# A change to a kernel

A Trainium2 kernel in raw Bass. Each change is traced through the code before it is run; then its result is given, and at the end why.

## The inputs

From the reference program:

~~~python
kernel_name = 'mk_cond_resid_d2_seqx_r2_80887e'
_drawn_inputs = setup_inputs
def setup_inputs(seed: int=0):
    np.random.seed(seed)
    _w = jnp.asarray
    def _rec_inputs():
        import jax
        import jax.numpy as jnp
        _rk = jax.random.key(seed)
        x = 0.5 + 0.2887 * jax.random.normal(jax.random.fold_in(_rk, 1), (2, 2048, 512), jnp.float32)
        _lenS = 2048 - jax.random.randint(jax.random.fold_in(_rk, 7), (2,), 0, max(1, 2048 // 4) + 1, jnp.int32)
        _lenS2 = 2048 - jax.random.randint(jax.random.fold_in(_rk, 8), (2,), 0, max(1, 2048 // 4) + 1, jnp.int32)
        condB_zX = jax.random.uniform(jax.random.fold_in(_rk, 11), (2,), jnp.float32, 0.0, 0.983423)
        condB_zY = jax.random.uniform(jax.random.fold_in(_rk, 12), (2,), jnp.float32, 0.0, 0.979075)
        condB_zR = jax.random.uniform(jax.random.fold_in(_rk, 13), (2,), jnp.float32, 0.0, 0.9968)
        itok_B_0_2 = jax.random.randint(jax.random.fold_in(_rk, 14), (2,), 0, 3, jnp.int32)
        return (x, condB_zX, condB_zY, condB_zR, itok_B_0_2)
    x, condB_zX, condB_zY, condB_zR, itok_B_0_2 = _rec_inputs()
    def _L0_cond_setup():
        import jax, jax.numpy as jnp
        import numpy as np
        key = jax.random.key(seed)
        k1, k2, k3, k4 = jax.random.split(key, 4)
        B, H, W = (64, 512, 512)
        return {'y': jax.random.uniform(k1, (B, H, W), dtype=jnp.float32), 'zX': jax.random.uniform(k2, (B, 1), dtype=jnp.float32), 'zY': jax.random.uniform(k3, (B, 1), dtype=jnp.float32), 'zR': jax.random.uniform(k4, (B, 1), dtype=jnp.float32), 'dx': 1, 'dy': 1}
    _L0_cond_all = _L0_cond_setup()
    _L0_cond_in = {k: v for k, v in _L0_cond_all.items() if k in ()}
    del _L0_cond_all
    def _L1_cond_setup():
        import jax, jax.numpy as jnp
        import numpy as np
        NEG_INF = -1e+30
        key = jax.random.key(seed)
        k1, k2, k3, k4, k5 = jax.random.split(key, 5)
        B, S, D, A = (16, 512, 512, 128)
        hidden = jax.random.normal(k1, (B, S, D), dtype=jnp.float32)
        W1 = jax.random.normal(k2, (D, A), dtype=jnp.float32) / np.sqrt(D)
        b1 = jax.random.normal(k3, (A,), dtype=jnp.float32) * 0.01
        v = jax.random.normal(k4, (A,), dtype=jnp.float32) / np.sqrt(A)
        prompt_type_ids = jax.random.randint(k5, (B,), 0, 3, dtype=jnp.int32)
        return {'hidden': hidden, 'W1': W1, 'b1': b1, 'v': v, 'prompt_type_ids': prompt_type_ids}
    _L1_cond_all = _L1_cond_setup()
    _L1_cond_in = {k: v for k, v in _L1_cond_all.items() if k in ('W1', 'b1', 'v')}
    del _L1_cond_all
    return {'x': x, 'condB_zX': condB_zX, 'condB_zY': condB_zY, 'condB_zR': condB_zR, 'itok_B_0_2': itok_B_0_2, 'L1_cond_W1': _L1_cond_in['W1'], 'L1_cond_b1': _L1_cond_in['b1'], 'L1_cond_v': _L1_cond_in['v']}
def setup_inputs(seed=0):
    import zlib
    import numpy as np
    out = dict(_drawn_inputs(seed))
    spreads = {}
    factors = {}
    for name, (base, spread) in spreads.items():
        noise = np.random.default_rng([zlib.crc32(name.encode()), seed]).standard_normal(out[name].shape)
        drawn = base * np.exp(spread * noise) if base else spread * noise
        out[name] = jnp.asarray(drawn.astype(out[name].dtype))
    for name, factor in factors.items():
        out[name] = (out[name] * factor).astype(out[name].dtype)
    return out
~~~

## The kernel

This version passes the check below. Parts that the changes do not touch are left out, as marked.

~~~python
from contextlib import ExitStack
import concourse.bass as bass
from concourse import mybir
NB = 2
S = 2048
D = 512
A = 128
P = 128
DC = D // P
R = P - 2
KG = 8
GB = 4
FULL = 2 * KG
REST = S - FULL * R
HALF = P // 2
PAIRS = NB * KG + 1
LAST = NB * FULL
TILES = LAST + 1
BIG = 1.0e30
V_MAX = 20.0
CLAMP = 80.0
XS = 4
OS = 6
ORDER = (0, 2, 1, 3)
ASIDE = (3, 5, 6, 7, 9, 10, 11, 13, 14, 15)
def build(nc, x, zX, zY, zR, itok, W1, b1, v, out):
    f32, i32 = mybir.dt.float32, mybir.dt.int32
    ALU, ACT = mybir.AluOpType, mybir.ActivationFunctionType
    ctx = ExitStack()
    with ctx:
        def sb(name, shape, dt=f32):
            return ctx.enter_context(nc.sbuf_tensor(name, shape, dt))
        def pb(name, shape):
            return ctx.enter_context(nc.psum_tensor(name, shape, f32))
        def sem(name):
            return ctx.enter_context(nc.semaphore(name))
        X1 = sb("X1", [P, TILES, D])
        xin = sb("xin", [P, XS, 2, D])
        XT = sb("XT", [P, S])[:, :]
        lr = sb("lr", [P, 3, 2, D])
        sq = sb("sq", [P, 3, 2, D])
        x1T = sb("x1T", [P, 2, DC, GB * P])
        outs = sb("outs", [P, OS, D])
# ... lines 44 to 47 left out
        ident = sb("ident", [P, P])
        offd = sb("offd", [P, P])
        tri = sb("tri", [P, 3, P])
        maskT = sb("maskT", [P, 2, P])
        triC = sb("triC", [P, 2, P])
        onesC = sb("onesC", [P, 3, P])
        scl = sb("scl", [P, 2])
        bia = sb("bia", [P, 2])
        W1s = sb("W1s", [P, DC, A])
        vb = sb("vb", [A, 2])
        zrow = sb("zrow", [1, 3, NB])
        vabs = sb("vabs", [A, 1])
        z = sb("z", [P, 3, 3])
        cdia = sb("cdia", [P, 3])
        nzR = sb("nzR", [P, 3])
# ... lines 63 to 88 left out
        near = ab[:, 0:2, :].rearrange("p s (q h d) -> p s q h d", q=2, h=2)
# ... lines 90 to 93 left out
        xps = pb("xps", [P, 2, D])
        tps = pb("tps", [P, 2, D])
        U = pb("U", [P, 2, D])
        hps = pb("hps", [P, D])
        sps = pb("sps", [P, D])
        LC, LN = 64, 128
        unit = hTz[0:1, :]
        rows = M4[0:1, 1, 0:2, :]
        zall, col, total, tall = sps[:, 256:262], U[:, 1, 0:2], sps[:, 264:265], sps[:, 265:267]
        s_x = [[sem(f"s_x_slot{k}_{h}") for h in range(2)] for k in range(XS)]
        s_small = sem("s_small")
        s_ti = sem("s_ti")
        s_w = sem("s_w")
        s_rows = sem("s_rows")
        s_zall = sem("s_zall")
        s_col = sem("s_col")
        s_vb = sem("s_vb")
        s_tf = sem("s_tf")
        s_tok = sem("s_tok")
        s_set = sem("s_set")
        s_z = sem("s_z")
        s_one = sem("s_one")
        s_con = sem("s_con")
        s_pat = sem("s_pat")
        s_msk = sem("s_msk")
        s_pool = sem("s_pool")
        s_tri = sem("s_tri")
        s_vabs = sem("s_vabs")
        s_v1 = sem("s_v1")
        s_bia = sem("s_bia")
        s_fast = sem("s_fast")
        s_sq = sem("s_sq")
        s_lr = sem("s_lr")
        s_A = sem("s_A")
        s_near = [sem(f"s_near_slot{k}") for k in range(2)]
        s_u = sem("s_u")
        s_ux = sem("s_ux")
        s_ud = sem("s_ud")
        s_sqd = sem("s_sqd")
        s_vert = sem("s_vert")
        s_ev = sem("s_ev")
        s_T = sem("s_T")
        s_xT = sem("s_xT")
        s_h = sem("s_h")
        s_hT = sem("s_hT")
        s_hz = sem("s_hz")
# ... lines 140 to 151 left out
        s_o = sem("s_o")
        s_store = [sem(f"s_store{k}") for k in range(OS)]
# ... lines 154 to 160 left out
        def tiles_of(p):
            return (2 * p,) if p == PAIRS - 1 else (2 * p, 2 * p + 1)
        def kind(p):
            return 2 if p == PAIRS - 1 else p % 2
        def group(k):
            return tuple(range(GB * k, GB * k + GB))
        def in_order(j):
            return LAST if j == LAST else GB * (j // GB) + ORDER[j % GB]
        def place(i):
            k, b = divmod(i, GB)
            return b // 2, R * (2 * k + b % 2)
        def bank(j):
            if j < LAST - 2:
                return U[:, j % 2, :]
            return tps[:, 0, :] if j == LAST else xps[:, j % 2, :]
        def carried(j):
            i = in_order(j)
            n, r = place(i)
            if r == R * (FULL - 1):
                return HALF * n, LAST
            return 0, i + 1 if i % 2 == 0 else i + GB - 1
        def aside(p):
            return sum(q <= p for q in ASIDE)
        def inside(p):
            return p + 1 - aside(p)
        def home(p):
            return U if p in (1, 3) else xps
        def gone(p):
            return {1: 0, 2: 1, 3: 2, 4: 3}.get(p, p)
        def loads_of(p, h):
            if p == PAIRS - 1:
                return 4 if h == 0 else 0
            return 3 if p < NB and h == 0 else 1
        def loaded(p, h):
            return 16 * sum(loads_of(q, h) for q in range(p % XS, p + 1, XS))
        def near_loaded(p):
            return 16 * sum(5 if q < NB else 4 for q in ASIDE if q <= p and (aside(q) - aside(p)) % 2 == 0)
        def stored(q):
            return 16 * (len(range(q, TILES, OS)) + (1 if LAST % OS == q else 0))
        @block.sync
        def _(sp):
            def load(p):
                to = xin[:, p % XS, :, :]
                if p >= XS:
                    q = p - XS
                    sp.wait_ge(s_lr, q + 1)
                    if q in ASIDE:
                        sp.wait_ge(s_ux, aside(q))
                    else:
                        sp.wait_ge(s_sq, inside(q))
                        sp.wait_ge(s_A, inside(q))
                if p == PAIRS - 1:
                    for n in range(NB):
                        at = HALF * n
                        sp.dma_start(to[at:at + REST + 1, 0, :], x[n, S - REST - 1:S, :]).then_inc(s_x[p % XS][0], 16)
                        sp.dma_start(to[at + REST + 1:at + REST + 2, 0, :], x[n, S - 2:S - 1, :]).then_inc(s_x[p % XS][0], 16)
                    return
                for h, i in enumerate(tiles_of(p)):
                    n, r = place(i)
                    if r == 0:
                        sp.dma_start(to[2:P, h, :], x[n, 1:P - 1, :]).then_inc(s_x[p % XS][h], 16)
                        sp.dma_start(to[0:1, h, :], x[n, 1:2, :]).then_inc(s_x[p % XS][h], 16)
                        sp.dma_start(to[1:2, h, :], x[n, 0:1, :]).then_inc(s_x[p % XS][h], 16)
                    else:
                        sp.dma_start(to[:, h, :], x[n, r - 1:r - 1 + P, :]).then_inc(s_x[p % XS][h], 16)
                if p in ASIDE:
                    m = aside(p)
                    if m > 2:
                        sp.wait_ge(s_ud, m - 2)
                    for h, i in enumerate(tiles_of(p)):
                        n, r = place(i)
                        for q in range(2):
                            at = r - 2 + 2 * q
                            sp.dma_start(near[:, m % 2, q, h, :], x[n, at:at + P, :]).then_inc(s_near[m % 2], 16)
            def store(j):
                i = in_order(j)
                src = outs[:, j % OS, :]
                sp.wait_ge(s_o, j + 1)
                if i == LAST:
                    for n in range(NB):
                        at = HALF * n + 1
                        sp.dma_start(out[n, S - REST:S, :], src[at:at + REST, :]).then_inc(s_store[j % OS], 16)
                else:
                    n, r = place(i)
                    sp.dma_start(out[n, r:r + R, :], src[1:R + 1, :]).then_inc(s_store[j % OS], 16)
            load(0)
            load(1)
            load(2)
            sp.dma_start(W1s[:, :, :], W1.rearrange("(p c) a -> p c a", c=DC)).then_inc(s_w, 16)
            for p in range(3, 2 * XS - 1):
                load(p)
            for k in range(KG):
                j = GB * (k - 1)
                for h in range(2):
                    if 2 * k + 2 * XS - 1 + h < PAIRS:
                        load(2 * k + 2 * XS - 1 + h)
                    if k >= 1:
                        store(j + 2 * h)
                        store(j + 2 * h + 1)
            for j in range(GB * (KG - 1), LAST):
                store(j)
            store(LAST)
            for q in range(OS):
                sp.wait_ge(s_store[q], stored(q))
        def x_there(eng, p, h):
            eng.wait_ge(s_x[p % XS][h], loaded(p, h))
        @block.scalar
        def _(act):
            for q, zz in enumerate((zX, zY, zR)):
                act.dma_start(zrow[:, q, :], zz.rearrange("(o n) -> o n", o=1)).then_inc(s_small, 16)
            act.dma_start(rows[:, 0, :], v.rearrange("(o a) -> o a", o=1)).then_inc(s_rows, 16)
            act.dma_start(rows[:, 1, :], b1.rearrange("(o a) -> o a", o=1)).then_inc(s_rows, 16)
            act.dma_start(ti[:, :], itok.rearrange("(o n) -> o n", o=1)).then_inc(s_ti, 16)
            act.wait_ge(s_one, 1)
            nc.scalar.activation(spare[:, :], one[:, :], ACT.Exp)
            def squared(p):
                w = len(tiles_of(p))
                for h in range(w):
                    x_there(act, p, h)
                if p >= 3:
                    act.wait_ge(s_ev, p - 2)
                nc.scalar.activation(sq[:, p % 3, 0:w, :], xin[:, p % XS, 0:w, :], ACT.Square).then_inc(s_sq, 1)
            def factor_of_x(p):
                n = kind(p)
                for h in range(2):
                    x_there(act, p, h)
                act.wait_ge(s_ev, gone(p))
                act.wait_ge(s_tri, 2)
                nc.scalar.activation(home(p)[:, :, :], xin[:, p % XS, :, :], ACT.Identity,
                                     bias=cdia[:, n:n + 1], scale=nzR[:, n:n + 1]).then_inc(s_u, 1)
            def keep_x1T(i):
                k = i // GB
                b = i - GB * k
                act.wait_ge(s_T, i + 1)
                if k >= 2:
                    act.wait_ge(s_h, k)
                nc.scalar.activation(x1T[:, k % 2, :, b * P:(b + 1) * P],
                                     tps[:, i % 2, :].rearrange("p (c t) -> p c t", c=DC), ACT.Copy).then_inc(s_xT, 1)
            def tanh(k):
                act.wait_ge(s_h, k + 2)
                if k >= 1:
                    act.wait_ge(s_s, k)
                if k == 0:
                    act.wait_ge(s_vb, 1)
                nc.scalar.activation(hT[:, :], hps[:, :], ACT.Tanh, bias=vb[:, 1:2]).then_inc(s_hT, 1)
            def tanh_last():
                act.wait_ge(s_hz, 1)
                nc.scalar.activation(hTz[:, :], xps[:, 0, 0:P], ACT.Tanh, bias=vb[:, 1:2]).then_inc(s_hzT, 1)
            def exp(k):
                i = GB * k
                act.wait_ge(s_s, k + 1)
                if k == 0:
                    act.wait_ge(s_bia, 2)
                nc.scalar.activation(e[:, i:i + GB], sps[:, i:i + GB], ACT.Exp,
                                     bias=bia[:, 0:1], scale=scl[:, 0:1]).then_inc(s_e, 1)
            def exp_last():
                act.wait_ge(s_s, KG)
                nc.scalar.activation(e[:, LAST:TILES], sps[:, LAST:TILES], ACT.Exp,
                                     bias=bia[:, 1:2], scale=scl[:, 1:2]).then_inc(s_e, 1)
            def weights(k):
                act.wait_ge(s_e, k + 1)
                if k >= 2:
                    act.wait_ge(s_U, GB * (k - 1))
                if k == 0:
                    act.wait_ge(s_msk, 2)
                for m in range(GB):
                    i = in_order(GB * k + m)
                    nc.scalar.activation(M4[:, k % 2, i - GB * k, :], maskT[:, 0, :], ACT.Copy, scale=e[:, i:i + 1]).then_inc(s_M, 1)
            def weights_last():
                act.wait_ge(s_e, KG + 1)
                nc.scalar.activation(Mz[:, :], maskT[:, 1, :], ACT.Copy, scale=e[:, LAST:TILES]).then_inc(s_M, 1)
            def carry(j):
                at, to = carried(j)
                act.wait_ge(s_U, j + 1)
                act.wait_ge(s_T, to + 1)
                nc.scalar.activation(X1[at:at + 1, to, :], bank(j)[0:1, :], ACT.Copy).then_inc(s_cz, 1)
            def columns():
                act.wait_ge(s_col, 1)
                nc.scalar.activation(vb[:, :], col, ACT.Copy).then_inc(s_vb, 1)
                nc.scalar.activation(vabs[:, :], col[:, 0:1], ACT.Abs).then_inc(s_vabs, 1)
                act.wait_ge(s_ti, 16)
                nc.scalar.activation(tfrow[:, :], ti[:, :], ACT.Copy).then_inc(s_tf, 1)
            columns()
            squared(0)
            squared(1)
            squared(2)
            for i in (0, 1):
                keep_x1T(i)
            factor_of_x(3)
            for i in (2, 3):
                keep_x1T(i)
            squared(4)
            for k in range(KG):
# ... lines 354 to 381 left out
                    carry(j + 2)
                    carry(j + 3)
                weights(k)
            weights_last()
            for j in range(GB * (KG - 1), LAST):
                carry(j)
            act.wait_ge(s_fast, 1)
            short = act.value_load(fasti[0:1, 0:1])
            with act.If(short == 0):
                for n in range(NB):
                    act.wait_ge(s_arg[n], 1)
                    nc.scalar.activation(ab[:, :, :], ab[:, :, :], ACT.Exp).then_inc(s_exp[n], 1)
                    for q, w in enumerate((w0, w1, w2)):
                        act.wait_ge(s_arg[n], 2)
                        nc.scalar.activation(w, w, ACT.Exp).then_inc(s_exp[n], 1)
                    for q in range(OS):
                        act.wait_ge(s_store[q], stored(q))
                    for c in range(DC):
                        act.wait_ge(s_nat[n], c + 1)
# ... lines 401 to 404 left out
                        at = HALF * n + 1
                        act.dma_start(out[n, S - REST:S, cols], natm[at:at + REST, :]).then_inc(s_gst[n], 16)
                    act.wait_ge(s_gst[n], 48 * DC)
            with act.Else():
                act.nop()
        @block.gpsimd
        def _(pool):
            seq = [0]
            def link(ins):
                seq[0] += 1
                ins.then_inc(s_pool, 1)
                pool.wait_ge(s_pool, seq[0])
            def left_right(p):
                w = len(tiles_of(p))
                src, to = xin[:, p % XS, 0:w, :], lr[:, p % 3, 0:w, :]
                for h in range(w):
                    x_there(pool, p, h)
                if p >= 3:
                    pool.wait_ge(s_ev, p - 2)
                pool.tensor_tensor(to[:, :, 0:D:D - 1], src[:, :, 1:D - 1:D - 3], src[:, :, 1:D - 1:D - 3], ALU.add)
                pool.tensor_tensor(to[:, :, 1:D - 1], src[:, :, 0:D - 2], src[:, :, 2:D], ALU.add).then_inc(s_lr, 1)
            def above_below(p):
                m = aside(p)
                pool.wait_ge(s_near[m % 2], near_loaded(p))
                pool.wait_ge(s_ev, p - 2)
                pool.tensor_tensor(sq[:, p % 3, :, :], near[:, m % 2, 0, :, :], near[:, m % 2, 1, :, :], ALU.add).then_inc(s_ud, 1)
            def local(p):
                left_right(p)
                if p in ASIDE:
                    above_below(p)
            pool.memset(one[:, :], 1.0).then_inc(s_one, 1)
            pool.memset(unit, 1.0).then_inc(s_one, 1)
            link(pool.memset(scl[:, 0:1], 1.0))
            link(pool.affine_select(out=scl[:, 0:1], in_=scl[:, 0:1], compare_op=ALU.is_ge, fill=0.0, base=R,
# ... lines 439 to 447 left out
            for side in (1, -1):
                link(pool.affine_select(out=offd[:, :], in_=offd[:, :], compare_op=ALU.not_equal, fill=1.0, base=side,
                                        pattern=[[-1, P]], channel_multiplier=1))
            pool.nop().then_inc(s_con, 1)
            pool.wait_ge(s_set, 3)
            for q in range(2):
# ... lines 454 to 460 left out
            link(pool.memset(maskT[0:1, 0, 0:1], 1.0))
            pool.nop().then_inc(s_msk, 1)
            def sums(k):
                for h in range(2):
                    pool.wait_ge(s_e, k + 1)
                    pool.wait_ge(s_cs, 2 * k + h + 1)
                    q = 2 * k + h
                    pool.tensor_tensor(cs[:, :, q + 1], cs[:, :, q], e[:, GB * k + h:GB * k + h + 3:2], ALU.add).then_inc(s_cs, 1)
            for p in range(5):
                local(p)
            for k in range(KG):
                if 2 * k + 5 < PAIRS:
                    local(2 * k + 5)
                sums(k)
                if 2 * k + 6 < PAIRS:
                    local(2 * k + 6)
        @block.vector
        def _(dve):
            vec = nc.vector
            def chain(s):
                seq = [0]
                def link(ins):
                    seq[0] += 1
                    ins.then_inc(s, 1)
                    dve.wait_ge(s, seq[0])
                return link
            link = chain(s_dve)
            glink = [chain(s) for s in s_dg]
            def settings():
                vec.memset(ident[:, :], 0.0).then_inc(s_set, 1)
                vec.memset(offd[:, :], 0.0).then_inc(s_set, 1)
                vec.memset(maskT[:, :, :], 1.0).then_inc(s_set, 1)
                link(vec.memset(scl[:, 1:2], 0.0))
                for n in range(NB):
                    link(vec.memset(scl[HALF * n:HALF * n + REST, 1:2], 1.0))
                    link(vec.memset(scl[HALF * n:HALF * n + 1, 1:2], 0.0))
                    link(vec.memset(scl[HALF * n + REST:HALF * n + REST + 1, 1:2], 1.0))
                link(vec.memset(onesC[:, :, :], 0.0))
                vec.memset(cs[:, :, 0:1], 0.0).then_inc(s_cs, 1)
                dve.wait_ge(s_pat, 1)
                for q, (a, b) in enumerate(((1, P), (1, HALF), (HALF + 1, P))):
                    link(vec.tensor_copy(onesC[:, q, a:b], scl[:, 0:1].to_broadcast([P, b - a])))
                link(vec.tensor_copy(cnt[:, :], cnti[:, :]))
                link(vec.tensor_copy(cnt[HALF:P, FULL:FULL + 1], cnt[HALF:P, FULL + 1:FULL + 2]))
                vec.memset(cnt[0:1, :], 1.0).then_inc(s_msk, 1)
            def constants():
                dve.wait_ge(s_zall, 1)
                each = zall.rearrange("p (q n) -> p q n", n=NB)
                for n in range(NB):
                    half = slice(HALF * n, HALF * (n + 1))
                    link(vec.tensor_copy(z[half, :, 2:3], each[half, :, n:n + 1]))
                link(vec.tensor_copy(z[:, :, 0:2], each))
                vec.tensor_scalar(nzR[:, :], z[:, 2, :], -1.0, None, ALU.mult).then_inc(s_z, 1)
                link(vec.tensor_tensor(cdia[:, :], z[:, 0, :], z[:, 1, :], ALU.add))
                link(vec.scalar_tensor_tensor(out=cdia[:, :], in0=cdia[:, :], scalar=-2.0, in1=z[:, 2, :], op0=ALU.mult, op1=ALU.add))
                link(vec.tensor_scalar(cdia[:, :], cdia[:, :], 1.0, None, ALU.add))
                dve.wait_ge(s_con, 1)
            def tridiagonal(n):
                by = U[:, 0, n * P:(n + 1) * P]
                link(vec.tensor_scalar(by, ident[:, :], cdia[:, n:n + 1], None, ALU.mult))
                vec.scalar_tensor_tensor(out=tri[:, n, :], in0=offd[:, :], scalar=z[:, 1, n:n + 1], in1=by,
                                         op0=ALU.mult, op1=ALU.add).then_inc(s_tri, 1)
            def evict(p):
                w, n, to = len(tiles_of(p)), kind(p), home(p)[:, 0:len(tiles_of(p)), :]
                if p in ASIDE:
                    m = aside(p)
                    dve.wait_ge(s_u, m)
                    vec.tensor_tensor(to, to, xin[:, p % XS, :, :], ALU.mult).then_inc(s_ux, 1)
                    dve.wait_ge(s_ux, m)
                    dve.wait_ge(s_ud, m)
                    vec.scalar_tensor_tensor(out=to, in0=sq[:, p % 3, :, :], scalar=z[:, 1, n:n + 1], in1=to,
                                             op0=ALU.mult, op1=ALU.add).then_inc(s_vert, 1)
                    dve.wait_ge(s_vert, m)
                else:
                    m = inside(p)
                    dve.wait_ge(s_A, m)
                    dve.wait_ge(s_sq, m)
                    vec.scalar_tensor_tensor(out=to, in0=sq[:, p % 3, 0:w, :], scalar=nzR[:, n:n + 1], in1=to,
                                             op0=ALU.mult, op1=ALU.add).then_inc(s_sqd, 1)
                    dve.wait_ge(s_sqd, m)
                dve.wait_ge(s_lr, p + 1)
                vec.scalar_tensor_tensor(out=X1[:, 2 * p:2 * p + w, :], in0=lr[:, p % 3, 0:w, :], scalar=z[:, 0, n:n + 1], in1=to,
                                         op0=ALU.mult, op1=ALU.add).then_inc(s_ev, 1)
            def biases():
                dve.wait_ge(s_v1, 1)
                for q in range(2):
                    vec.tensor_scalar(bia[:, q:q + 1], total, scl[:, q:q + 1], -1.0, ALU.mult, ALU.mult).then_inc(s_bia, 1)
            def decision():
                vec.tensor_copy(tf[:, :], tall).then_inc(s_tok, 1)
                link(vec.tensor_scalar(f[:, 0:1], tall[:, 0:1], 0.0, None, ALU.is_equal))
                link(vec.tensor_scalar(f[:, 1:2], tall[:, 1:2], 0.0, f[:, 0:1], ALU.is_equal, ALU.mult))
                vec.tensor_scalar(fasti[:, :], total, V_MAX, f[:, 1:2], ALU.is_le, ALU.mult).then_inc(s_fast, 1)
            def types():
                dve.wait_ge(s_tok, 1)
# ... lines 555 to 565 left out
            def first_carries():
                for n in range(NB):
                    i = 2 * n
                    dve.wait_ge(s_T, i + 1)
                    vec.memset(X1[0:1, i, :], 0.0).then_inc(s_c, 1)
            def factors(k):
                i = GB * k
                dve.wait_ge(s_L, k + 1)
                if k == KG - 1:
                    dve.wait_ge(s_Lz, 1)
                count = cnt[:, 2 * k:2 * k + 2].rearrange("p (o h) -> p o h", o=1).to_broadcast([P, NB, 2])
                vec.tensor_tensor(sps[:, LN + i:LN + i + GB].rearrange("p (n h) -> p n h", n=NB),
                                  sps[:, LC + i:LC + i + GB].rearrange("p (n h) -> p n h", n=NB), count, ALU.mult).then_inc(s_lc, 1)
                dve.wait_ge(s_lc, k + 1)
                vec.reciprocal(fac[:, i:i + GB], sps[:, LN + i:LN + i + GB]).then_inc(s_f, 1)
            def factors_last():
                dve.wait_ge(s_Lz, 1)
                vec.tensor_tensor(sps[:, LN + LAST:LN + TILES], sps[:, LC + LAST:LC + TILES], cnt[:, FULL:FULL + 1], ALU.mult).then_inc(s_lc, 1)
                dve.wait_ge(s_lc, KG + 1)
                vec.reciprocal(fac[:, LAST:TILES], sps[:, LN + LAST:LN + TILES]).then_inc(s_f, 1)
            def output(j):
                i = in_order(j)
                dve.wait_ge(s_U, j + 1)
                dve.wait_ge(s_f, j // GB + 1)
                if j >= OS:
                    dve.wait_ge(s_store[j % OS], 16 * (j // OS))
                if j < LAST:
                    dve.wait_ge(s_cz, j + 1)
                vec.scalar_tensor_tensor(out=outs[:, j % OS, :], in0=bank(j), scalar=fac[:, i:i + 1], in1=X1[:, i, :],
                                         op0=ALU.mult, op1=ALU.add).then_inc(s_o, 1)
            def middle(j):
                output(j)
                output(j + 1)
            def ending():
                middle(GB * (KG - 2))
                middle(GB * (KG - 2) + 2)
                factors(KG - 1)
                factors_last()
                for j in range(GB * (KG - 1), TILES):
                    output(j)
            settings()
            constants()
            tridiagonal(0)
            tridiagonal(1)
            biases()
            decision()
            for p in range(4):
                evict(p)
            for k in range(KG - 1):
                j = GB * (k - 1)
                if k >= 1:
                    middle(j)
                evict(2 * k + 4)
# ... lines 619 to 626 left out
            def general(n):
                lk = glink[n]
                a_f, b_f, a_b, b_b = (ab[:, q, :] for q in range(4))
                def turned(to, full, rest):
                    for h in range(2):
                        lk(vec.transpose(tb[:, :, :], full(h)))
# ... lines 633 to 646 left out
                def score_columns(h):
                    lk(vec.tensor_copy(wide, col[:, :, 2 * n + h:2 * n + h + 1].to_broadcast([P, KG, P])))
                    return wide
# ... lines 650 to 690 left out
                for c in range(DC):
# ... lines 692 to 717 left out
                        for b in range(2):
                            at = HALF * n + 32 * b
                            lk(vec.tensor_copy(natm[at:at + 32, 32 * q:32 * q + 32], tbm[32 * q:32 * q + 32, 32 * b:32 * b + 32]))
                    half = slice(HALF * n, HALF * (n + 1))
                    lk(vec.tensor_tensor(natm[half, :], natm[half, :], X1[half, LAST, cols], ALU.add))
                    vec.nop().then_inc(s_nat[n], 1)
            dve.wait_ge(s_fast, 1)
            short = dve.value_load(fasti[0:1, 0:1])
            with dve.If(short == 0):
                ending()
                types()
                for n in range(NB):
                    general(n)
            with dve.Else():
                ending()
        @block.tensor
        def _(pe):
            mm = nc.tensor.matmul
            def stencil(p):
                n = kind(p)
                pe.wait_ge(s_tri, 1 if p == 0 else max(n + 1, 2))
                if gone(p) >= 1:
                    pe.wait_ge(s_ev, gone(p))
                for h, i in enumerate(tiles_of(p)):
                    x_there(pe, p, h)
                    last = mm(home(p)[:, h, :], tri[:, n, :], xin[:, p % XS, h, :], start=True, stop=True)
                last.then_inc(s_A, 1)
            def turn(i):
                pe.wait_ge(s_ev, i // 2 + 1)
                if i >= 2:
                    pe.wait_ge(s_xT, i - 1)
                for c in range(DC):
                    last = nc.tensor.transpose(tps[:, i % 2, c * P:(c + 1) * P], X1[:, i, c:D:DC], ident[:, :])
                last.then_inc(s_T, 1)
            def w1_product(k, part=slice(0, GB * P)):
                pe.wait_ge(s_xT, GB * k + part.stop // P)
                if k >= 1:
                    pe.wait_ge(s_hT, k)
                else:
                    pe.wait_ge(s_w, 16)
                for c in range(DC):
                    last = mm(hps[:, part], W1s[:, c, :], x1T[:, k % 2, c, part], start=(c == 0), stop=(c == DC - 1))
                last.then_inc(s_h, 1)
            def w1_last():
                pe.wait_ge(s_xT, TILES)
                pe.wait_ge(s_ev, PAIRS)
                for c in range(DC):
                    last = mm(xps[:, 0, 0:P], W1s[:, c, :], x1T[:, KG % 2, c, 0:P], start=(c == 0), stop=(c == DC - 1))
                last.then_inc(s_hz, 1)
            def scores(k):
                pe.wait_ge(s_hT, k + 1)
                if k >= 1:
                    pe.wait_ge(s_f, k)
                else:
                    pe.wait_ge(s_fast, 1)
                for b, i in enumerate(group(k)):
                    last = mm(sps[:, i:i + 1], hT[:, b * P:(b + 1) * P], vb[:, 0:1], start=True, stop=True)
                if k == KG - 1:
                    pe.wait_ge(s_hzT, 1)
                    last = mm(sps[:, LAST:TILES], hTz[:, :], vb[:, 0:1], start=True, stop=True)
                last.then_inc(s_s, 1)
            def lengths(k):
                i = GB * k
                to = sps[:, LC + i:LC + i + GB]
                pe.wait_ge(s_e, KG + 1 if k == KG - 1 else k + 1)
                pe.wait_ge(s_msk, 2)
                pe.wait_ge(s_cs, 2 * k + 2)
                mm(to, triC[:, 0, :], e[:, i:i + GB], start=True, stop=False)
                mm(to, onesC[:, 0, :], cs[:, :, 2 * k:2 * k + 2], start=False, stop=True).then_inc(s_L, 1)
            def lengths_last():
                to = sps[:, LC + LAST:LC + TILES]
                pe.wait_ge(s_cs, 2 * KG + 1)
                mm(to, triC[:, 1, :], e[:, LAST:TILES], start=True, stop=False)
                mm(to, onesC[:, 1, :], cs[:, 0, FULL:FULL + 1], start=False, stop=False)
                mm(to, onesC[:, 2, :], cs[:, 1, FULL:FULL + 1], start=False, stop=True).then_inc(s_Lz, 1)
            def pooled(j):
                i, k = in_order(j), j // GB
                pe.wait_ge(s_M, j + 1)
                if j == 0:
                    pe.wait_ge(s_tri, 3)
                if j == LAST:
                    pe.wait_ge(s_cz, LAST)
                elif j >= 2:
                    pe.wait_ge(s_cz, j - 1)
                else:
                    pe.wait_ge(s_c, j + 1)
                if 2 <= j < LAST - 2:
                    pe.wait_ge(s_o, j - 1)
                weights = Mz[:, :] if j == LAST else M4[:, k % 2, i - GB * k, :]
                mm(bank(j), weights, X1[:, i, :], start=True, stop=True).then_inc(s_U, 1)
            def warm(*widths):
                for w in widths:
                    mm(hps[:, 0:w], one[:, 0:1].to_broadcast([P, P]), one[:, 0:1].to_broadcast([P, w]), start=True, stop=True)
            pe.wait_ge(s_one, 2)
            warm(448, 448)
            pe.wait_ge(s_small, 48)
            mm(zall, unit, zrow[:, :, :], start=True, stop=True).then_inc(s_zall, 1)
            pe.wait_ge(s_rows, 32)
            mm(col[:, 0:1], rows[:, 0, :], one[0:1, 0:1], start=True, stop=True)
            mm(col[:, 1:2], rows[:, 1, :], one[0:1, 0:1], start=True, stop=True).then_inc(s_col, 1)
            warm(192)
            pe.wait_ge(s_z, 1)
            pe.wait_ge(s_vabs, 1)
            pe.wait_ge(s_tf, 1)
            mm(total, one[:, 0:1].to_broadcast([A, P]), vabs[:, :], start=True, stop=True)
            mm(tall, unit, tfrow[:, :], start=True, stop=True).then_inc(s_v1, 1)
            stencil(0)
            stencil(1)
            warm(256)
            for i in (0, 1):
                turn(i)
            stencil(2)
            for i in (2, 3):
                turn(i)
            w1_product(0, slice(0, 2 * P))
            w1_product(0, slice(2 * P, GB * P))
            for k in range(KG):
# ... lines 835 to 850 left out
                if k + 1 < KG:
                    for i in group(k + 1)[2:4]:
                        turn(i)
                if k >= 1:
                    pooled(j + 2)
                    pooled(j + 3)
                lengths(k)
            lengths_last()
            for j in range(GB * (KG - 1), TILES):
                pooled(j)
_INS = ["x", "condB_zX", "condB_zY", "condB_zR", "itok_B_0_2", "L1_cond_W1", "L1_cond_b1", "L1_cond_v"]
def kernel(**inputs):
    import numpy as np
    import concourse.bacc as bacc
    from concourse.bass_utils import run_bass_kernel_spmd
    nc = bacc.Bacc("TRN2", target_bir_lowering=False, num_devices=1)
    arrays, args = {}, []
    for name in _INS:
        a = np.ascontiguousarray(inputs[name])
        arrays[f"in_{name}"] = a
        args.append(nc.dram_tensor(f"in_{name}", a.shape, mybir.dt.from_np(a.dtype), kind="ExternalInput").ap())
    out = nc.dram_tensor("out", (NB, S, D), mybir.dt.float32, kind="ExternalOutput").ap()
    build(nc, *args, out)
    r = run_bass_kernel_spmd(nc, [arrays], core_ids=[0])
    return r.results[0]["out"]
~~~

## The check

Each version is built for the chip and then run in the instruction-level simulator with its race detector on. The run must end, and the outputs must be finite and agree with the reference within bounds. A version can fail by a data race, a semaphore race, a deadlock, NaN or inf, wrong values, a read of memory that it has not written, or a refusal by the build. The simulator fills memory that was never written with NaN and refuses most reads of bytes that still belong to an earlier tile.

## Change 1, to the kernel above

~~~diff
--- before.py
+++ after.py
@@ -52,6 +52,7 @@
         triC = sb("triC", [P, 2, P])
         onesC = sb("onesC", [P, 3, P])
         scl = sb("scl", [P, 2])
+        nscl = sb("nscl", [P, 2])
         bia = sb("bia", [P, 2])
         W1s = sb("W1s", [P, DC, A])
         vb = sb("vb", [A, 2])
@@ -100,6 +101,7 @@
         unit = hTz[0:1, :]
         rows = M4[0:1, 1, 0:2, :]
         zall, col, total, tall = sps[:, 256:262], U[:, 1, 0:2], sps[:, 264:265], sps[:, 265:267]
+        zhalf = U[:, 1, 8:14]
         s_x = [[sem(f"s_x_slot{k}_{h}") for h in range(2)] for k in range(XS)]
         s_small = sem("s_small")
         s_ti = sem("s_ti")
@@ -112,9 +114,13 @@
         s_tok = sem("s_tok")
         s_set = sem("s_set")
         s_z = sem("s_z")
+        s_zh = sem("s_zh")
+        s_zlast = sem("s_zlast")
         s_one = sem("s_one")
         s_con = sem("s_con")
         s_pat = sem("s_pat")
+        s_scl = sem("s_scl")
+        s_nscl = sem("s_nscl")
         s_msk = sem("s_msk")
         s_pool = sem("s_pool")
         s_tri = sem("s_tri")
@@ -130,6 +136,11 @@
         s_ux = sem("s_ux")
         s_ud = sem("s_ud")
         s_sqd = sem("s_sqd")
+        s_A0 = sem("s_A0")
+        s_sq0 = sem("s_sq0")
+        s_lr0 = sem("s_lr0")
+        s_sqd0 = sem("s_sqd0")
+        s_ev0 = sem("s_ev0")
         s_vert = sem("s_vert")
         s_ev = sem("s_ev")
         s_T = sem("s_T")
@@ -219,41 +230,49 @@
                     n, r = place(i)
                     if r == 0:
                         sp.dma_start(to[2:P, h, :], x[n, 1:P - 1, :]).then_inc(s_x[p % XS][h], 16)
+                    else:
+                        sp.dma_start(to[:, h, :], x[n, r - 1:r - 1 + P, :]).then_inc(s_x[p % XS][h], 16)
+                for h, i in enumerate(tiles_of(p)):
+                    n, r = place(i)
+                    if r == 0:
                         sp.dma_start(to[0:1, h, :], x[n, 1:2, :]).then_inc(s_x[p % XS][h], 16)
                         sp.dma_start(to[1:2, h, :], x[n, 0:1, :]).then_inc(s_x[p % XS][h], 16)
-                    else:
-                        sp.dma_start(to[:, h, :], x[n, r - 1:r - 1 + P, :]).then_inc(s_x[p % XS][h], 16)
-                if p in ASIDE:
-                    m = aside(p)
-                    if m > 2:
-                        sp.wait_ge(s_ud, m - 2)
-                    for h, i in enumerate(tiles_of(p)):
-                        n, r = place(i)
-                        for q in range(2):
-                            at = r - 2 + 2 * q
-                            sp.dma_start(near[:, m % 2, q, h, :], x[n, at:at + P, :]).then_inc(s_near[m % 2], 16)
+            def load_near(p):
+                m = aside(p)
+                if m > 2:
+                    sp.wait_ge(s_ud, m - 2)
+                for h, i in enumerate(tiles_of(p)):
+                    n, r = place(i)
+                    for q in range(2):
+                        at = r - 2 + 2 * q
+                        sp.dma_start(near[:, m % 2, q, h, :], x[n, at:at + P, :]).then_inc(s_near[m % 2], 16)
             def store(j):
                 i = in_order(j)
                 src = outs[:, j % OS, :]
                 sp.wait_ge(s_o, j + 1)
                 if i == LAST:
-                    for n in range(NB):
-                        at = HALF * n + 1
-                        sp.dma_start(out[n, S - REST:S, :], src[at:at + REST, :]).then_inc(s_store[j % OS], 16)
+                    sp.dma_start(out[0, S - REST:S, :], src[1:REST + 1, :]).then_inc(s_store[j % OS], 16)
                 else:
                     n, r = place(i)
                     sp.dma_start(out[n, r:r + R, :], src[1:R + 1, :]).then_inc(s_store[j % OS], 16)
             load(0)
             load(1)
             load(2)
-            sp.dma_start(W1s[:, :, :], W1.rearrange("(p c) a -> p c a", c=DC)).then_inc(s_w, 16)
-            for p in range(3, 2 * XS - 1):
+            load(3)
+            sp.dma_start(W1s[:, :, :], W1.rearrange("(c p) a -> p c a", p=P)).then_inc(s_w, 16)
+            load_near(3)
+            for p in range(4, 2 * XS - 1):
                 load(p)
+                if p in ASIDE:
+                    load_near(p)
             for k in range(KG):
                 j = GB * (k - 1)
                 for h in range(2):
-                    if 2 * k + 2 * XS - 1 + h < PAIRS:
-                        load(2 * k + 2 * XS - 1 + h)
+                    p = 2 * k + 2 * XS - 1 + h
+                    if p < PAIRS:
+                        load(p)
+                    if p in ASIDE:
+                        load_near(p)
                     if k >= 1:
                         store(j + 2 * h)
                         store(j + 2 * h + 1)
@@ -273,6 +292,11 @@
             act.dma_start(ti[:, :], itok.rearrange("(o n) -> o n", o=1)).then_inc(s_ti, 16)
             act.wait_ge(s_one, 1)
             nc.scalar.activation(spare[:, :], one[:, :], ACT.Exp)
+            def squared_first():
+                x_there(act, 0, 0)
+                nc.scalar.activation(sq[:, 0, 0, :], xin[:, 0, 0, :], ACT.Square).then_inc(s_sq0, 1)
+                x_there(act, 0, 1)
+                nc.scalar.activation(sq[:, 0, 1, :], xin[:, 0, 1, :], ACT.Square).then_inc(s_sq, 1)
             def squared(p):
                 w = len(tiles_of(p))
                 for h in range(w):
@@ -340,10 +364,25 @@
                 nc.scalar.activation(vabs[:, :], col[:, 0:1], ACT.Abs).then_inc(s_vabs, 1)
                 act.wait_ge(s_ti, 16)
                 nc.scalar.activation(tfrow[:, :], ti[:, :], ACT.Copy).then_inc(s_tf, 1)
+            def halves():
+                act.wait_ge(s_zh, 1)
+                each = zhalf.rearrange("p (q n) -> p q n", n=NB)
+                for n in range(NB):
+                    half = slice(HALF * n, HALF * (n + 1))
+                    nc.scalar.activation(z[half, :, 2:3], each[half, :, n:n + 1], ACT.Copy).then_inc(s_zlast, 1)
+            def biases():
+                act.wait_ge(s_v1, 1)
+                act.wait_ge(s_nscl, 1)
+                for q in range(2):
+                    nc.scalar.activation(bia[:, q:q + 1], total, ACT.Copy, scale=nscl[:, q:q + 1]).then_inc(s_bia, 1)
+            halves()
             columns()
-            squared(0)
+            act.wait_ge(s_scl, 1)
+            nc.scalar.activation(nscl[:, :], scl[:, :], ACT.Copy, scale=-1.0).then_inc(s_nscl, 1)
+            squared_first()
             squared(1)
             squared(2)
+            biases()
             for i in (0, 1):
                 keep_x1T(i)
             factor_of_x(3)
@@ -385,6 +424,8 @@
             weights_last()
             for j in range(GB * (KG - 1), LAST):
                 carry(j)
+            act.wait_ge(s_o, TILES)
+            act.dma_start(out[1, S - REST:S, :], outs[HALF + 1:HALF + REST + 1, LAST % OS, :]).then_inc(s_store[LAST % OS], 16)
             act.wait_ge(s_fast, 1)
             short = act.value_load(fasti[0:1, 0:1])
             with act.If(short == 0):
@@ -414,6 +455,12 @@
                 seq[0] += 1
                 ins.then_inc(s_pool, 1)
                 pool.wait_ge(s_pool, seq[0])
+            def left_right_first():
+                src, to = xin[:, 0, :, :], lr[:, 0, :, :]
+                for h, s_done in enumerate((s_lr0, s_lr)):
+                    x_there(pool, 0, h)
+                    pool.tensor_tensor(to[:, h, 0:D:D - 1], src[:, h, 1:D - 1:D - 3], src[:, h, 1:D - 1:D - 3], ALU.add)
+                    pool.tensor_tensor(to[:, h, 1:D - 1], src[:, h, 0:D - 2], src[:, h, 2:D], ALU.add).then_inc(s_done, 1)
             def left_right(p):
                 w = len(tiles_of(p))
                 src, to = xin[:, p % XS, 0:w, :], lr[:, p % 3, 0:w, :]
@@ -466,7 +513,8 @@
                     pool.wait_ge(s_cs, 2 * k + h + 1)
                     q = 2 * k + h
                     pool.tensor_tensor(cs[:, :, q + 1], cs[:, :, q], e[:, GB * k + h:GB * k + h + 3:2], ALU.add).then_inc(s_cs, 1)
-            for p in range(5):
+            left_right_first()
+            for p in range(1, 5):
                 local(p)
             for k in range(KG):
                 if 2 * k + 5 < PAIRS:
@@ -498,6 +546,7 @@
                 link(vec.memset(onesC[:, :, :], 0.0))
                 vec.memset(cs[:, :, 0:1], 0.0).then_inc(s_cs, 1)
                 dve.wait_ge(s_pat, 1)
+                vec.nop().then_inc(s_scl, 1)
                 for q, (a, b) in enumerate(((1, P), (1, HALF), (HALF + 1, P))):
                     link(vec.tensor_copy(onesC[:, q, a:b], scl[:, 0:1].to_broadcast([P, b - a])))
                 link(vec.tensor_copy(cnt[:, :], cnti[:, :]))
@@ -505,12 +554,9 @@
                 vec.memset(cnt[0:1, :], 1.0).then_inc(s_msk, 1)
             def constants():
                 dve.wait_ge(s_zall, 1)
-                each = zall.rearrange("p (q n) -> p q n", n=NB)
-                for n in range(NB):
-                    half = slice(HALF * n, HALF * (n + 1))
-                    link(vec.tensor_copy(z[half, :, 2:3], each[half, :, n:n + 1]))
-                link(vec.tensor_copy(z[:, :, 0:2], each))
-                vec.tensor_scalar(nzR[:, :], z[:, 2, :], -1.0, None, ALU.mult).then_inc(s_z, 1)
+                vec.tensor_copy(z[:, :, 0:2], zall.rearrange("p (q n) -> p q n", n=NB)).then_inc(s_z, 1)
+                dve.wait_ge(s_z, 1)
+                dve.wait_ge(s_zlast, 2)
                 link(vec.tensor_tensor(cdia[:, :], z[:, 0, :], z[:, 1, :], ALU.add))
                 link(vec.scalar_tensor_tensor(out=cdia[:, :], in0=cdia[:, :], scalar=-2.0, in1=z[:, 2, :], op0=ALU.mult, op1=ALU.add))
                 link(vec.tensor_scalar(cdia[:, :], cdia[:, :], 1.0, None, ALU.add))
@@ -520,6 +566,16 @@
                 link(vec.tensor_scalar(by, ident[:, :], cdia[:, n:n + 1], None, ALU.mult))
                 vec.scalar_tensor_tensor(out=tri[:, n, :], in0=offd[:, :], scalar=z[:, 1, n:n + 1], in1=by,
                                          op0=ALU.mult, op1=ALU.add).then_inc(s_tri, 1)
+            def evict_first():
+                for h in range(2):
+                    dve.wait_ge(s_A if h else s_A0, 1)
+                    dve.wait_ge(s_sq if h else s_sq0, 1)
+                    vec.scalar_tensor_tensor(out=xps[:, h, :], in0=sq[:, 0, h, :], scalar=nzR[:, 0:1], in1=xps[:, h, :],
+                                             op0=ALU.mult, op1=ALU.add).then_inc(s_sqd if h else s_sqd0, 1)
+                    dve.wait_ge(s_sqd if h else s_sqd0, 1)
+                    dve.wait_ge(s_lr if h else s_lr0, 1)
+                    vec.scalar_tensor_tensor(out=X1[:, h, :], in0=lr[:, 0, h, :], scalar=z[:, 0, 0:1], in1=xps[:, h, :],
+                                             op0=ALU.mult, op1=ALU.add).then_inc(s_ev if h else s_ev0, 1)
             def evict(p):
                 w, n, to = len(tiles_of(p)), kind(p), home(p)[:, 0:len(tiles_of(p)), :]
                 if p in ASIDE:
@@ -541,11 +597,8 @@
                 dve.wait_ge(s_lr, p + 1)
                 vec.scalar_tensor_tensor(out=X1[:, 2 * p:2 * p + w, :], in0=lr[:, p % 3, 0:w, :], scalar=z[:, 0, n:n + 1], in1=to,
                                          op0=ALU.mult, op1=ALU.add).then_inc(s_ev, 1)
-            def biases():
+            def decision():
                 dve.wait_ge(s_v1, 1)
-                for q in range(2):
-                    vec.tensor_scalar(bia[:, q:q + 1], total, scl[:, q:q + 1], -1.0, ALU.mult, ALU.mult).then_inc(s_bia, 1)
-            def decision():
                 vec.tensor_copy(tf[:, :], tall).then_inc(s_tok, 1)
                 link(vec.tensor_scalar(f[:, 0:1], tall[:, 0:1], 0.0, None, ALU.is_equal))
                 link(vec.tensor_scalar(f[:, 1:2], tall[:, 1:2], 0.0, f[:, 0:1], ALU.is_equal, ALU.mult))
@@ -606,10 +659,10 @@
             settings()
             constants()
             tridiagonal(0)
+            link(vec.tensor_scalar(nzR[:, :], z[:, 2, :], -1.0, None, ALU.mult))
             tridiagonal(1)
-            biases()
-            decision()
-            for p in range(4):
+            evict_first()
+            for p in range(1, 4):
                 evict(p)
             for k in range(KG - 1):
                 j = GB * (k - 1)
@@ -721,6 +774,7 @@
                     half = slice(HALF * n, HALF * (n + 1))
                     lk(vec.tensor_tensor(natm[half, :], natm[half, :], X1[half, LAST, cols], ALU.add))
                     vec.nop().then_inc(s_nat[n], 1)
+            decision()
             dve.wait_ge(s_fast, 1)
             short = dve.value_load(fasti[0:1, 0:1])
             with dve.If(short == 0):
@@ -733,9 +787,14 @@
         @block.tensor
         def _(pe):
             mm = nc.tensor.matmul
+            def stencil_first():
+                pe.wait_ge(s_tri, 1)
+                for h, s_done in enumerate((s_A0, s_A)):
+                    x_there(pe, 0, h)
+                    mm(xps[:, h, :], tri[:, 0, :], xin[:, 0, h, :], start=True, stop=True).then_inc(s_done, 1)
             def stencil(p):
                 n = kind(p)
-                pe.wait_ge(s_tri, 1 if p == 0 else max(n + 1, 2))
+                pe.wait_ge(s_tri, max(n + 1, 2))
                 if gone(p) >= 1:
                     pe.wait_ge(s_ev, gone(p))
                 for h, i in enumerate(tiles_of(p)):
@@ -743,11 +802,14 @@
                     last = mm(home(p)[:, h, :], tri[:, n, :], xin[:, p % XS, h, :], start=True, stop=True)
                 last.then_inc(s_A, 1)
             def turn(i):
-                pe.wait_ge(s_ev, i // 2 + 1)
+                if i == 0:
+                    pe.wait_ge(s_ev0, 1)
+                else:
+                    pe.wait_ge(s_ev, i // 2 + 1)
                 if i >= 2:
                     pe.wait_ge(s_xT, i - 1)
                 for c in range(DC):
-                    last = nc.tensor.transpose(tps[:, i % 2, c * P:(c + 1) * P], X1[:, i, c:D:DC], ident[:, :])
+                    last = nc.tensor.transpose(tps[:, i % 2, c * P:(c + 1) * P], X1[:, i, c * P:(c + 1) * P], ident[:, :])
                 last.then_inc(s_T, 1)
             def w1_product(k, part=slice(0, GB * P)):
                 pe.wait_ge(s_xT, GB * k + part.stop // P)
@@ -769,6 +831,8 @@
                 if k >= 1:
                     pe.wait_ge(s_f, k)
                 else:
+                    pe.wait_ge(s_bia, 2)
+                if k == KG - 1:
                     pe.wait_ge(s_fast, 1)
                 for b, i in enumerate(group(k)):
                     last = mm(sps[:, i:i + 1], hT[:, b * P:(b + 1) * P], vb[:, 0:1], start=True, stop=True)
@@ -809,21 +873,21 @@
                 for w in widths:
                     mm(hps[:, 0:w], one[:, 0:1].to_broadcast([P, P]), one[:, 0:1].to_broadcast([P, w]), start=True, stop=True)
             pe.wait_ge(s_one, 2)
-            warm(448, 448)
+            warm(448, 320)
             pe.wait_ge(s_small, 48)
             mm(zall, unit, zrow[:, :, :], start=True, stop=True).then_inc(s_zall, 1)
+            mm(zhalf, unit, zrow[:, :, :], start=True, stop=True).then_inc(s_zh, 1)
             pe.wait_ge(s_rows, 32)
             mm(col[:, 0:1], rows[:, 0, :], one[0:1, 0:1], start=True, stop=True)
             mm(col[:, 1:2], rows[:, 1, :], one[0:1, 0:1], start=True, stop=True).then_inc(s_col, 1)
             warm(192)
+            stencil_first()
             pe.wait_ge(s_z, 1)
             pe.wait_ge(s_vabs, 1)
             pe.wait_ge(s_tf, 1)
             mm(total, one[:, 0:1].to_broadcast([A, P]), vabs[:, :], start=True, stop=True)
             mm(tall, unit, tfrow[:, :], start=True, stop=True).then_inc(s_v1, 1)
-            stencil(0)
             stencil(1)
-            warm(256)
             for i in (0, 1):
                 turn(i)
             stencil(2)
@@ -854,9 +918,14 @@
                 if k >= 1:
                     pooled(j + 2)
                     pooled(j + 3)
-                lengths(k)
+                if k < KG - 1:
+                    lengths(k)
+            last = GB * (KG - 1)
+            pooled(last)
+            pooled(last + 1)
+            lengths(KG - 1)
             lengths_last()
-            for j in range(GB * (KG - 1), TILES):
+            for j in range(last + 2, TILES):
                 pooled(j)
 _INS = ["x", "condB_zX", "condB_zY", "condB_zR", "itok_B_0_2", "L1_cond_W1", "L1_cond_b1", "L1_cond_v"]
 def kernel(**inputs):
~~~

### Trace

**1. Hunks in order.**
- New SBUF `nscl` [128, 2].
- New PSUM view `zhalf = U[:, 1, 8:14]`, in the bank of `col = U[:, 1, 0:2]`.
- New semaphores `s_zh`, `s_zlast`, `s_scl`, `s_nscl`, `s_A0`, `s_sq0`, `s_lr0`, `s_sqd0`, `s_ev0`.
- SP: `load` reordered, `load_near` split off, the last store halved, `W1` layout `(c p) a`.
- ACT: `squared_first`, `halves`, `biases`, the `nscl` write, the second half of the last store.
- Pool: `left_right_first`.
- DVE: nop on `s_scl`, `constants` shortened, `evict_first`, `nzR` moved, `decision()` moved after the main loop.
- PE: `stencil_first`, `turn(0)` on `s_ev0`, contiguous transpose slices, `scores` waits, `zhalf` matmul, `warm(256)` removed, tail reordered.

**2. Bank of `zhalf` and `col` (`U[:, 1]`, one 2 KiB bank).**
PE issues the `zhalf` matmul `.then_inc(s_zh, 1)`, then `pe.wait_ge(s_rows, 32)`, then two matmuls into `col[:, 0:1]` and `col[:, 1:2]`, 128 partitions each.
ACT `halves()` waits only `act.wait_ge(s_zh, 1)` and reads `zhalf` for partitions 0–63, then 64–127, incrementing `s_zlast` to 2.
Is the ACT read ordered against the `col` writes? PE waits before them on `s_one`, `s_small` and `s_rows` only. `s_rows` comes from ACT's DMAs, issued long before `halves`. `s_zlast` is waited on by DVE alone. ACT waits `s_col` only in `columns()`, after `halves()`.
So PE writes columns 0:2 while ACT may read columns 8:14 of one bank, in the same quadrants. The Trainium skill, "PSUM — Partial Sum Buffer", states that two engines on one bank and quadrant collide even at disjoint columns, and that a bank must be guarded by semaphore. This pair is unordered on every schedule: a bank conflict, at the start of the run.

**3. Bank `sps` with ACT `biases` and DVE `decision`.**
`biases` reads `total` = `sps[:, 264:265]` after `s_v1`. PE `scores(0)` writes `sps[:, 0:4]` only after `pe.wait_ge(s_bia, 2)`, which both ACT reads increment. That pair is closed.
`decision()` now runs after DVE's main loop (k = 0..6) and reads `tall` and `total` in `sps` after `s_v1` only. The `s_fast` wait moved from `scores(0)` to `scores(7)`.
- `scores(7)` waits `s_fast`, so it follows the last `decision` op. The earlier three precede that op through `link`.
- `lengths(7)` waits `s_e` ≥ 9, which follows `scores(7)`.
- `lengths(6)` precedes `factors(6)` through `s_L` ≥ 7, if `factors(6)` is in the loop body. Those lines (619–626) are left out.
- ACT `exp(6)` precedes `lengths(6)` through `s_e` ≥ 7.

No printed line shows a conflict here. The data survive: `start=True` clears bits only, and the columns written (0..32, 64..96, 128..160) miss 264..266.

**4. Deadlock from the moved `decision`?**
`scores(7)` needs `s_fast`, so DVE must finish its loop without `scores(7)`. The printed loop reaches `middle(20)` and `evict(16)` at k = 6. `ending()` begins at `middle(24)`, after `decision`. `output(20..23)` needs `pooled(20..23)`, which PE issues at k = 6 (j = 20), before trip 7. `evict(16)` needs `stencil(16)`, whose place lies in lines 835–850, left out. The printed lines form no cycle.

**5. `z`, `cdia`, `nzR`.**
ACT writes `z[half, :, 2:3]`, DVE writes `z[:, :, 0:2]`: disjoint bytes. DVE waits `s_z` ≥ 1 and `s_zlast` ≥ 2 before `cdia`. `nzR` is written with `link` after `tridiagonal(0)`, before `tridiagonal(1)`. ACT `factor_of_x` reads it behind `act.wait_ge(s_tri, 2)`, the increment of `tridiagonal(1)`. `evict_first` follows the link on DVE. Both of these readers are covered.

**6. `zall` read against `total`/`tall` writes in `sps`.**
DVE's single copy of `zall` increments `s_z`. PE has `pe.wait_ge(s_z, 1)` before `mm(total, ...)`, which orders them.

**7. `stencil(1)` writes `U[:, 0]` and `U[:, 1]`.**
It waits `s_tri` ≥ 2, so `by` in `U[:, 0]` is finished and, through `s_zlast`, `halves` too. `columns()` reads `col` twice; PE waits `s_vabs`, carried by the second read, and `s_tf`.

**8. `nscl` and the nop.**
`vec.nop().then_inc(s_scl, 1)` is a sequencer instruction and is no completion signal. The `scl[:, 1:2]` memsets before it each carry `link`, a wait on their own increment. `scl[:, 0:1]` is taken through `dve.wait_ge(s_pat, 1)`; the increment of `s_pat` is in left-out lines. `biases` waits `s_nscl` ≥ 1. Value: `total * (-scl)` equals the old `total * scl * -1`. An `ACT.Copy` with a [128, 1] fp32 SBUF scale reading PSUM is a permitted form: ScalarE reads PSUM and takes pointer scales.

**9. Split of pair 0, counts.**
Half 0 uses `s_A0`, `s_sq0`, `s_lr0`, `s_sqd0`, `s_ev0`. Half 1 increments `s_A`, `s_sq`, `s_lr`, `s_sqd`, `s_ev` once each, so `inside(1)` = 2 and `s_lr` ≥ 2 in `evict(1)` still match. PE writes `xps[:, 1]` while DVE works on `xps[:, 0]`: different banks. `stencil(2)` waits `gone(2)` = 1, the half-1 eviction, issued after half 0 on DVE's in-order queue. `turn(0)` waits `s_ev0`, `turn(1)` waits `s_ev` ≥ 1. `load(4)` waits `s_lr`, `s_sq`, `s_A` ≥ 1, carried by the half-1 instructions. In `left_right_first` each Pool op reads `xin` and writes separate `lr` columns on its own partitions.

**10. Loads.**
For p = 0: h = 0 has r = 0 (3 DMAs, 48), h = 1 has r = 126 (1 DMA, 16), as `loads_of` gives. `load_near` runs for 3, then 5, 6, then 7, 9, 10, 11, 13, 14, 15, covering `ASIDE`. `near_loaded` counts 4 per pair, since no member of `ASIDE` is below 2. p reaches 22, where both tests are false.

**11. Layout of `W1`.**
`W1s[p, c]` now holds row c·128 + p. The transpose of `X1[:, i, c*128:(c+1)*128]` puts feature c·128 + p on partition p. They agree.

**12. Last store.**
`LAST % OS` = 32 % 6 = 2. `stored(2)` = 16 × (6 + 1) = 112: j = 2, 8, 14, 20, 26 give 80, SP and ACT add 16 each. ACT waits `s_o` ≥ 33 first, and DVE runs `ending()` in both branches before `general`, so no cycle arises. `output(32)` waits `s_store[2]` ≥ 80 before either half issues.

**13. PE tail.**
`pooled(28)` needs `s_M` ≥ 29 from `weights(7)`, `s_cz` ≥ 27, `s_o` ≥ 27. `output(26)` needs `s_f` ≥ 7, not 8, and precedes `factors(7)` in `ending()`. `pooled(29)` needs `s_o` ≥ 28, from `output(27)`, also ahead of `factors(7)`. Then `lengths(7)` releases `factors(7)`. The order resolves.

**14. Weighing.**
Counts, layouts and the tail hold. The one fault shown by printed lines is step 2: ACT's reads of `zhalf` and PE's `col` matmuls share bank `U[:, 1]` with no semaphore between them. It lacks ordering on every schedule and is met in the setup, before the places that depend on left-out lines. The forecast is a PSUM bank conflict reported as a data race.

Verdict before the run: it fails with a data race (chance of passing: 22 in 100).

### Result

The version failed with a data race.

~~~text
PsumBankConflict: PSUM bank conflict (core 0): PE WRITE(U) and the earlier Activation READ(U) both use PSUM bank 5, partitions 0-31, and nothing orders them: the earlier instruction is Activation instruction #8 and engine PE is only synchronized with Activation instructions through #0.
Prior Instruction I-256 : ACT Activation wait:S[s_zh]>=1 out=[dt.float32@z_set+2:[[9, 64], [3, 3]]] in=[dt.float32@U_set+520:[[1024, 64], [2, 3]], 0, 1, 0] func=ActivationFunctionType.Copy  update:S[s_zlast]++1
Current Instruction I-3345 :  PE Matmult wait:S[s_rows]>=32 out=[dt.float32@U_set+512:[[1024, 128], [1, 1]]] in=[dt.float32@one_set:[[1, 1], [1, 1]], dt.float32@M4_set+512:[[1024, 1], [1, 128]]] start_tensor_calc=True stop_tensor_calc=True tile_size=(32, 128) tile_position=(0, 0) 
~~~

## Trying a fix

Step 2 found this fault. I-256 is the first `zhalf` read in `halves()`, I-3345 the first `col` matmul, and bank 5 is `U[:, 1]`. PE must wait until both reads have raised `s_zlast` to 2; `columns()` follows `halves()` anyway.

~~~diff
--- before.py
+++ after.py
@@ -879,4 +879,5 @@
             mm(zhalf, unit, zrow[:, :, :], start=True, stop=True).then_inc(s_zh, 1)
             pe.wait_ge(s_rows, 32)
+            pe.wait_ge(s_zlast, 2)
             mm(col[:, 0:1], rows[:, 0, :], one[0:1, 0:1], start=True, stop=True)
             mm(col[:, 1:2], rows[:, 1, :], one[0:1, 0:1], start=True, stop=True).then_inc(s_col, 1)
~~~

Both `col` matmuls now follow both ACT reads, in all partitions. No cycle arises: `halves()` needs only `s_zh`, which PE raises earlier. No count changes, since each of the two reads adds 1 to `s_zlast`. The remaining risk is a later fault hidden by this early stop, chiefly around the moved `decision()` and the left-out lines 835 to 850; the printed orderings there hold, so a pass is likely. Chance of passing: 84 in 100.

The patched version passed the check.

The pass confirms the cause: with `pe.wait_ge(s_zlast, 2)` the bank conflict is gone, and no later fault shows in the simulator; the patched version was not run on a chip. The patch cures the fault and keeps every part of the change. PE now holds the `col` matmuls and all behind them for ACT's reads. By the printed lines, placing `zhalf` in `tps[:, 1, 8:14]` would also separate the two; that was not run.

## Why change 1 failed

The rule comes from the Trainium skill, "PSUM — Partial Sum Buffer": two engines on one bank and 32-partition quadrant at the same time collide even at disjoint columns. In the original kernel no other engine read `U[:, 1]` before the `col` matmuls.

On a chip (not run), an overlap would raise `PSUM_COLLISION` and could give ACT wrong values for `z[half, :, 2:3]`.

The trace in hindsight. The trace's forecast was right, and step 2 decided it. One detail of step 3 is short: the first op of `decision()`, the copy into `tf`, carries `.then_inc(s_tok, 1)` and no `link` of its own; it precedes the last op through the `link` of the op behind it. The step's conclusion stands. Step 13 is incomplete where it says that `lengths(7)` releases `factors(7)`: `factors(7)` also waits `s_Lz` ≥ 1, which `lengths_last()` raises directly after, so the order still resolves.

Steps 3 and 4 rested on left-out loop bodies (`factors(6)`, `stencil(16)`), and step 8 on the unseen increment of `s_pat`. The patched version adds one PE wait in the setup and leaves those places as they were, so its run settles these doubts for the simulator: the moved `decision()` gave no conflict in `sps` and no deadlock, and the nop on `s_scl` raised no race. It settles nothing about the chip. The trace named no second fault, and the run showed none.

To carry over. When a change adds a small PSUM view, find its 2 KiB bank and list every other view in that bank. Accesses by two engines to the same bank and quadrant, reads as well as writes, need a semaphore path from the completion of the earlier to the start of the later, whatever the columns.
